# A change to a kernel

A Trainium2 kernel in raw Bass. Each change is traced through the code before it is run; then its result is given, and at the end why.

## The inputs

The reference program's inputs, by name, type and shape:

~~~text
x: float32 [3125, 256]
src: int32 [50000]
dst: int32 [50000]
edge_weight: float32 [50000]
edge_weight_n2: float32 [50000]
L0_gnn_W1: float32 [4, 64, 256]
L0_gnn_a1: float32 [4, 128]
L0_gnn_W2: float32 [256, 256]
L0_gnn_a2: float32 [512]
L1_gnn_gamma: float32 [256]
L1_gnn_beta: float32 [256]
L1_gnn_W_in: float32 [256, 256]
L1_gnn_b_in: float32 [256]
L1_gnn_W_out: float32 [256, 256]
L1_gnn_b_out: float32 [256]
L1_gnn_W_x2i: float32 [512, 512]
L1_gnn_b_x2i: float32 [512]
L1_gnn_W_h2h: float32 [256, 512]
~~~

## The kernel

This version passes the check below. Parts that the changes do not touch are left out, as marked.

~~~python
import concourse.bass as bass
from concourse import mybir
from contextlib import ExitStack, contextmanager
F32, I32, BF16, U32 = mybir.dt.float32, mybir.dt.int32, mybir.dt.bfloat16, mybir.dt.uint32
ALU, ACT, AX = mybir.AluOpType, mybir.ActivationFunctionType, mybir.AxisListType
N, D, E = 3125, 256, 50000
HEADS, HID = 4, 64
TN = 125
NT = N // TN
CH = 128
SH = 14
EC = 392
EP = EC * CH
IQ, IP = 4, 104
NI = IQ * IP
G = 8
NG = NI // G
TURN = 16
RING = 8
# ... lines 20 to 34 stand in the diff
        self.eng, self.sem, self.done, self.here, self.turn, self.per = eng, sem, 0, 0, None, 0
    def step(self, ins):
        ins.then_inc(self.sem, 1)
        self.here += 1
    def wait(self, back=0):
        n = self.done + self.here - back
        self.eng.wait_ge(self.sem, n if self.turn is None else self.turn * self.per + n)
# ... lines 42 to 45 left out
    def loop(self, turns, per):
        self.done, self.here = self.done + self.here, 0
        with self.eng.Fori(0, turns) as i:
            self.turn, self.per = i, per
            yield i
            assert self.here == per, (self.here, per)
        self.turn, self.done, self.here = None, self.done + turns * per, 0
# ... lines 53 to 87 left out
def build(nc, x, src, dst, edge_weight, edge_weight_n2, W1, a1, W2, a2, gamma, beta,
          W_in, b_in, W_out, b_out, W_x2i, b_x2i, W_h2h, out):
    ctx = ExitStack()
    with ctx:
        held = []
        def sem(name):
            held.append(nc.alloc_semaphore(name=name))
            return held[-1]
# ... lines 96 to 98 left out
                def _(pool):
                    nc.clear_and_free_semaphores(held)
            held.clear()
        def fence(block, name, engines=("sync", "scalar", "tensor", "vector")):
            s_here = sem(name)
            for which in engines:
                def program(eng):
                    eng.drain().then_inc(s_here, 1)
# ... lines 107 to 109 left out
        def sb(name, shape, dt=F32, scope=ctx):
            return scope.enter_context(nc.sbuf_tensor(name, shape, dt))
        def dram(name, shape, dt=F32):
            return nc.dram_tensor(name, shape, dt, kind="Internal").ap()
        rec_half = dram("rec_half", (EP, 4))
        rec_dst = dram("rec_dst", (EP, 4))
        row_local = dram("row_local", (NI * CH,), BF16)
        row_other = dram("row_other", (NI * CH,), BF16)
        tile_tab = dram("tile_tab", (NI,), I32)
# ... lines 119 to 125 stand in the diff
        col = sb("col", [128, 128])
        item_no = sb("item_no", [128, IQ])
        ident = sb("ident", [128, 128])
# ... lines 129 to 131 left out
        KD = D // 128
        x_sb = sb("x_sb", [TN, NT, D])
        x_flat = x_sb[:].rearrange("p t d -> p (t d)")
# ... lines 135 to 146 stand in the diff
                    "weight": sb(name + "_weight", [128, NI]), "tiles": sb(name + "_tiles", [1, NI], I32)}
        it_d = item_arrays("dst")
        high = sb("high", [128, NI])
        same_f = sb("same_f", [IP, IQ * CH])
        same_b = sb("same_b", [IP, IQ * CH])
# ... lines 152 to 163 left out
        def scatter(name, pool, rec, to, first, last, ready=None):
            s_stage, s_turn = sem(name + "_stage"), sem(name + "_turn")
            s_free = [sem(name + f"_free{h}") for h in range(2)]
            flat = rec[:].rearrange("p j f -> p (j f)")
            def half(g, r, h, first_use):
                if not first_use:
                    pool.wait_ge(s_free[h], r * (16 * SH))
                at = (g * 2 + h) * SH
                nc.gpsimd.tensor_copy(stage_p[:, h, :], place_i[:, bass.ds(at, SH)]).then_inc(s_stage, 1)
                nc.gpsimd.tensor_copy(stage_r[:, h, :, :].rearrange("p a f -> p (a f)"),
                                      flat[:, bass.ds(at * 4, SH * 4)]).then_inc(s_stage, 1)
                pool.wait_ge(s_stage, r * 4 + (2 * h + 2))
                pool.sem_inc(s_turn, 1)
                for k in range(SH):
                    nc.gpsimd.indirect_dma_start(to, bass.IndirectOffsetOnAxis(ap=stage_p[:, h, k:k + 1], axis=0),
                                                 stage_r[:, h, k, :], None).then_inc(s_free[h], 16)
# ... lines 180 to 184 left out
            for h in range(2):
                pool.wait_ge(s_free[h], (last - first) * 16 * SH)
# ... lines 187 to 202 left out
        def rank(name, tmp):
            digit, equal, run, place, tot, cnt, incl, off = tmp
            s_tot, s_sum, s_turn = sem(name + "_tot"), sem(name + "_sum"), sem(name + "_turn")
            def vector(dve, c, rec, low, buckets):
# ... lines 207 to 210 left out
                dve.drain().then_inc(s_tot, 1)
# ... lines 212 to 223 left out
                with c.loop(buckets // 2, 6) as i:
# ... lines 225 to 232 left out
                    dve.sem_inc(s_turn, 1)
                    take(0)
                    c.wait(0)
                    dve.sem_inc(s_turn, 1)
# ... lines 237 to 245 left out
            def tensor(pe, buckets):
                pe.wait_ge(s_tot, 1)
                nc.tensor.matmul(bank[0][:, 0:buckets], below[:], tot[:, 0:buckets], start=True, stop=True)
                nc.tensor.matmul(bank[0][:, 128:128 + buckets], ones[:], tot[:, 0:buckets], start=True, stop=True)
# ... lines 250 to 255 stand in the diff
            wgt_s = sb("wgt_s", [128, EC], F32, scope)
            wgt_d = sb("wgt_d", [128, EC], F32, scope)
            place_i = sb("place_i", [128, EC], I32, scope)
            stage_p = sb("stage_p", [128, 2, SH], I32, scope)
            stage_r = sb("stage_r", [128, 2, SH, 4], F32, scope)
            digit = sb("digit", [128, EC], F32, scope)
            equal = sb("equal", [128, 3, EC], F32, scope)
            run = sb("run", [128, 2, EC], F32, scope)
            place = sb("place", [128, EC], F32, scope)
# ... lines 265 to 270 left out
            s_iota, s_x, s_pad, s_in, s_c = (sem(k) for k in ("iota", "in_x", "pad", "in_edges", "order_c"))
            s_w, s_rd, s_recd, s_fl, s_fm, s_wt = (sem(k) for k in ("in_w", "rec_d_out", "rec_d_made", "falls_v", "falls_m", "w_trans"))
            s_blank = sem("blank")
            s_zero = nc.alloc_semaphore(name="back_zero")
            with nc.Block() as block:
                @block.sync
                def _(sp):
# ... lines 278 to 282 left out
                    for t, a, shift in ((dst_i, dst, 0), (next_i, dst, 1), (src_i, src, 0), (wgt_d, edge_weight, 0),
                                        (wgt_s, edge_weight_n2, 0)):
                        for lo, hi in ((0, even), (even, full)):
                            sp.dma_start(t[lo:hi, :], a[shift + lo * EC:shift + hi * EC].rearrange("(p j) -> p j", j=EC)).then_inc(s_in, 16)
                        sp.dma_start(t[full:full + 1, 0:rest - shift],
                                     a[shift + full * EC:E].rearrange("(o j) -> o j", o=1)).then_inc(s_in, 16)
                    sp.dma_start(x_sb[:], x.rearrange("(t p) d -> p t d", p=TN)).then_inc(s_x, 16)
                    with nc.allow_non_contiguous_dma(reason="a few hundred words"):
                        for i, (W, a, heads) in enumerate(((W1.rearrange("h o i -> (h o) i"), a1, HEADS),
# ... lines 292 to 295 left out
                            for half in range(2):
                                for h in range(heads):
                                    for k in range(KD):
                                        lo, hi = max(h * hid, k * 128), min((h + 1) * hid, (k + 1) * 128)
                                        if lo < hi:
                                            sp.dma_start(a_blk[i][lo - k * 128:hi - k * 128, k, half * heads + h:half * heads + h + 1],
                                                         a[h:h + 1, half * hid + lo - h * hid:half * hid + hi - h * hid].rearrange("o n -> n o")).then_inc(s_w, 16)
                                            loads += 1
                    sp.wait_ge(s_recd, 1)
                    sp.dma_start(rec_dst.rearrange("(p j) f -> p j f", p=128), rec_d[:]).then_inc(s_rd, 16)
                    sp.wait_ge(s_rd, 16)
                    sp.wait_ge(s_x, 16)
                    sp.wait_ge(s_w, 16 * loads)
                    sp.sem_inc(s_wt, 1)
                @block.gpsimd
                def _(pool):
# ... lines 312 to 318 stand in the diff
                    v = nc.vector
                    for t in a_blk:
# ... lines 321 to 326 left out
                    v.drain().then_inc(s_pad, 1)
                    v.memset(ones[:], 1.0)
                    v.memset(eps[:], EPS)
# ... lines 330 to 335 stand in the diff
                    c.wait()
                    v.drain().then_inc(s_recd, 1)
                    c(v.tensor_tensor(equal[:, 0, :], dst_i[:], next_i[:], ALU.is_gt))
                    c(v.tensor_reduce(falls[:], equal[:, 0, :], AX.X, ALU.add))
                    v.drain().then_inc(s_fl, 1)
                    sort_digit(c, rec_d, digit, False)
                    count_all(c, digit, equal, tot, NT)
                    c.wait()
                    v.drain().then_inc(s_fl, 1)
# ... lines 345 to 349 left out
                def _(pe):
# ... lines 351 to 355 left out
                    for i, heads in enumerate((HEADS, 1)):
                        for k in range(KD):
                            for m in range(KD):
                                nc.tensor.transpose(bank[2 + 3 * i + k][:, m * 128:(m + 1) * 128], w_nat[i][:, m, k * 128:(k + 1) * 128], ident[:])
# ... lines 360 to 362 left out
                                                 a_blk[i][:, m, 0:2 * heads], start=(m == 0), stop=(m == KD - 1))
                    pe.drain().then_inc(s_wt, 1)
# ... lines 365 to 373 stand in the diff
                            nc.scalar.activation(w_aug[i][:, k, 0:D], bank[2 + 3 * i + k][:, 0:D], ACT.Copy)
                            nc.scalar.activation(w_aug[i][:, k, D:D + 2 * heads], bank[4 + 3 * i][:, k * 2 * heads:(k + 1) * 2 * heads], ACT.Copy)
            end_stage()
            rec_u = rec_d
            s_c, s_pl, s_sc, s_re = (sem(k) for k in ("sort_c", "sort_places", "sort_scattered", "sort_reload"))
            passes = [rank(f"rank{i}", tmp) for i in range(2)]
            with nc.Block() as block:
                @block.vector
                def _(dve):
                    flag = dve.value_load(disorder[0:1, 0:1], min_val=0, max_val=1)
                    with dve.If(flag != 0):
                        c = Chain(dve, s_c)
                        for i in range(2):
                            if i:
                                dve.wait_ge(s_re, 16)
                            passes[i][0](dve, c, rec_u, i == 0, TN if i == 0 else NT)
                            dve.drain().then_inc(s_pl, 1)
                            dve.wait_ge(s_sc, i + 1)
                @block.tensor
                def _(pe):
                    flag = pe.value_load(disorder[0:1, 0:1], min_val=0, max_val=1)
                    with pe.If(flag != 0):
                        for i in range(2):
                            passes[i][1](pe, TN if i == 0 else NT)
                @block.gpsimd
                def _(pool):
                    flag = pool.value_load(disorder[0:1, 0:1], min_val=0, max_val=1)
                    with pool.If(flag != 0):
                        for i in range(2):
                            pool.wait_ge(s_pl, i + 1)
                            scatter(f"sort{i}", pool, rec_u, rec_dst if i else rec_half, 0, EC // (2 * SH))
                            pool.sem_inc(s_sc, 1)
                @block.sync
                def _(sp):
                    flag = sp.value_load(disorder[0:1, 0:1], min_val=0, max_val=1)
                    with sp.If(flag != 0):
# ... lines 410 to 418 stand in the diff
            start, end, sc, ec, n, ib, dl, tmp = t25
            ge = sb(name + "_ge", [IP, IQ, NT], F32, scope)
# ... lines 421 to 423 left out
            tcol_i = sb(name + "_tcol_i", [IP, IQ], I32, scope)
            jcol_i = sb(name + "_jcol_i", [IP, IQ], I32, scope)
            rows = sb(name + "_rows", [IP, IQ, CH * 4], F32, scope)
            loc = sb(name + "_loc", [IP, IQ, CH], F32, scope)
            oth = sb(name + "_oth", [IP, IQ, CH], F32, scope)
            wg = sb(name + "_wg", [IP, IQ, CH], F32, scope)
            hi = sb(name + "_hi", [IP, IQ, CH], F32, scope)
            lo = sb(name + "_lo", [IP, IQ, CH], F32, scope)
            loc_b = sb(name + "_loc_b", [IP, IQ, CH], BF16, scope)
            lo_b = sb(name + "_lo_b", [IP, IQ, CH], BF16, scope)
            prev = sb(name + "_prev", [IP, 2], F32, scope)
            whole = sb(name + "_whole", [IP, 2], F32, scope)
            s_c, s_j, s_rows, s_t, s_tl, s_rw, s_tr, s_ed, s_b = (sem(name + k) for k in (
                "_c", "_j", "_rows", "_t", "_tl", "_rw", "_tr", "_ed", "_b"))
            f = rows[:].rearrange("p q (s f) -> p q s f", f=4)
            key = f[:, :, :, 0]
# ... lines 440 to 520 left out
            def _(sp):
                sp.wait_ge(s_tl, 48)
            @block.tensor
            def _(pe):
                pe.wait_ge(s_rw, 1)
                for b, t in enumerate((loc, oth, wg, hi)):
                    for q in range(IQ):
                        nc.tensor.transpose(bank[b][:, q * IP:(q + 1) * IP], t[:, q, :], ident[0:IP, 0:IP])
                pe.drain().then_inc(s_tr, 1)
        def row_stats(block, name, done=None):
            s_c, s_v, s_q = sem(name + "_c"), sem(name + "_v"), sem(name + "_q")
# ... lines 532 to 554 left out
            def _(act):
                act.wait_ge(s_v, 1)
                nc.scalar.activation(rstd[:], rstd[:], ACT.Sqrt, bias=eps[0:TN, :]).then_inc(s_q, 1)
        def project(block, scope, name, srcs, weights, bias, width, func, finish, store, prepare=None, act_ahead=None):
            K = KD * srcs
            s_input, s_turned, s_cols, s_product, s_taken, s_c = (sem(name + k) for k in ("_h", "_tr", "_ht", "_z", "_zc", "_c"))
# ... lines 561 to 570 left out
                def _(dve):
                    dve.sem_inc(s_input, 2)
                    prepare(dve, Chain(dve, s_c), flow)
# ... lines 574 to 618 left out
            def _(sp):
                for b in range(2):
                    sp.sem_inc(s_stored[b], 16)
                alternate(sp, NT, lambda n, b, r: store(sp, n, b, flow))
                for b in range(2):
                    sp.wait_ge(s_stored[b], 16 + 16 * ((NT + 1 - b) // 2))
# ... lines 625 to 639 left out
            def _(dve):
                c = Chain(dve, s_c)
                d4 = d_part[:, 0:NT * 3 * heads].rearrange("p (t m h) -> p m t h", m=3, h=heads)
                for k in range(3):
                    for t, o in ((s_tab[:, 0:heads * NT], s_part[:, k, 0:heads * NT]),
                                 (d_tab[:, 0:heads * NT].rearrange("p (t h) -> p t h", h=heads), d4[:, k])):
                        c(nc.vector.tensor_copy(o, t))
                        if k < 2:
                            c(nc.vector.tensor_tensor(t, t, o, ALU.subtract))
        def edge_softmax(block, scope, name, H):
            s_selected, s_looked, s_summed, s_c = (sem(name + k) for k in ("_sel", "_look", "_sum", "_c"))
            WAYS = 4
# ... lines 652 to 666 left out
            def _(sp):
                sp.sem_inc(s_selected, WAYS)
                def load(n, b, r):
                    sp.wait_ge(s_selected, n + 1)
                    sp.dma_start(rows_l[:, b, :], rows_of(row_local, n)).then_inc(s_rows[b], 16)
                    sp.dma_start(rows_o[:, b, :], rows_of(row_other, n)).then_inc(s_rows[b], 16)
                staggered(sp, NG, ((load, 0),), ways=WAYS)
# ... lines 674 to 765 left out
            def _(act):
                act.wait_ge(s_turned, 1)
                for h in range(H):
                    nc.scalar.activation(e_t[:, h, :], bank[h][0:IP, :], ACT.Copy)
                act.drain().then_inc(s_terms, 1)
# ... lines 771 to 806 left out
            def _(act):
                if H == 1:
                    nc.scalar.activation(w_all[:, 0:NI].unsqueeze(1), e_all[:], ACT.Exp)
                else:
                    w5 = w_all[:].rearrange("e (n h) -> e h n", h=H + 1)
                    nc.scalar.activation(w5[:, 0:H, :], e_all[:], ACT.Exp)
                    nc.scalar.activation(w5[:, H, :], it_d["weight"][:], ACT.Copy)
        def aggregate(name, table, it, W, into, weight=None, heads=1, beside=None):
            RB = TURN if heads == 1 else 2 * TURN
# ... lines 816 to 822 left out
            with ExitStack() as scope:
# ... lines 824 to 827 left out
                with nc.Block() as block:
# ... lines 829 to 852 left out
                    def _(act):
# ... lines 854 to 857 left out
                        def scale(n, k, r):
# ... lines 859 to 861 left out
                            for h in range(HH):
                                last = nc.scalar.activation(scaled[:, k % RING, h * HID:(h + 1) * HID], rows[:, k, h * HID:(h + 1) * HID],
# ... lines 864 to 910 left out
                    def _(dve):
# ... lines 912 to 933 left out
                        def tiles_of(n):
                            return nc.values_load_multi_w_load_instructions(
                                it["tiles"][0:1, bass.ds(n, TURN)], engines=[mybir.EngineType.DVE], min_val=0, max_val=NT - 1,
                                skip_runtime_bounds_check_because="the items' tiles are sums of at most NT marks, less one")[1]
# ... lines 938 to 951 left out
                        at = (turns - 1) * RB
# ... lines 953 to 959 left out
                    def _(pe):
                        def product(i, k):
# ... lines 962 to 965 left out
                            if heads == 1:
                                pe.wait_ge(s_rows[k], i * 16 + 16)
                                nc.tensor.matmul(o[:, 0:W], sel[:, k % RING, :], rows[:, k, 0:W], start=True, stop=True).then_inc(s_product, 1)
# ... lines 969 to 973 left out
                        if other is None:
                            with pe.Fori(0, turns) as i:
                                for k in range(RB):
                                    product(i, k)
                        else:
                            def pair(j, begin=False, end=False):
                                for b in range(2):
                                    for k in range(RB):
# ... lines 982 to 984 left out
                                        if not (begin and b == 0):
                                            other.close_part(pe, j * 2 + (b - 1), 1 - b, j + (b - 1), k)
                            other.begin(pe)
                            pair(0, begin=True)
                            with pe.Fori(1, turns // 2 - 1) as j:
# ... lines 990 to 1055 stand in the diff
            if isinstance(n, int) and n == 0:
                act.wait_ge(s_norm, 1)
            act.wait_ge(flow.s_turned, n + 1)
            nc.scalar.activation(flow.hbuf[:, b, :], x_flat[:, bass.ds(n * D, D)], ACT.Relu, scale=rstd[:, bass.ds(n, 1)],
                                 bias=shift[:, bass.ds(n, 1)]).then_inc(flow.s_input, 1)
        with ExitStack() as scope:
# ... lines 1062 to 1077 stand in the diff
                fence(block, "f4")
                with ExitStack() as inner:
                    edge_softmax(block, inner, "es1", HEADS)
            held.append(s_zero)
            end_stage()
        W = WA
        aggregate("ag1", z_tab, it_d, W, acc[0:TN, :], heads=HEADS)
        with ExitStack() as scope:
# ... lines 1086 to 1089 left out
            s_mn, s_ex = sem("s_mn"), sem("s_ex")
            def prep_elu(dve, c, flow):
                v = nc.vector
                a3 = acc[0:TN, :].rearrange("p (t w) -> p t w", w=W)
# ... lines 1094 to 1116 left out
                def _(pool):
                    send_back("bk2", pool, part1, part2)
# ... lines 1119 to 1140 left out
        s_rc, s_c, s_p, s_p2, s_v, s_q, s_w, s_h = (sem("bn" + k) for k in ("_rc", "_c", "_p", "_p2", "_v", "_q", "_w", "_h"))
        s_blank, s_turn_w, s_fold = sem("bn_blank"), sem("bn_turn_w"), sem("bn_fold")
        with ExitStack() as scope:
# ... lines 1144 to 1149 left out
            with nc.Block() as block:
# ... lines 1151 to 1176 left out
                def _(pool):
                    nc.gpsimd.memset(b_cols[:], 0.0)
                    nc.gpsimd.memset(third[:, 0:2], 0.0)
                    nc.gpsimd.memset(third[:, 2:3], 1.0)
                    nc.gpsimd.memset(hb_all[:, :, D:HW], 1.0)
                    pool.drain().then_inc(s_blank, 1)
                    send_back("bk3", pool, part2, ROUNDS)
                @block.tensor
                def _(pe):
                    pe.wait_ge(s_blank, 1)
                    pe.wait_ge(s_turn_w, 1)
                    for i in range(2):
                        for m in range(KD):
                            for k in range(KD):
                                last = nc.tensor.transpose(bank[2 + i][:, (m * KD + k) * 128:(m * KD + k + 1) * 128],
# ... lines 1192 to 1204 left out
                def _(act):
                    for i in range(2):
                        act.wait_ge(s_fold, 2)
                        nc.scalar.activation(w_t[:, i, :], bank[2 + i][:], ACT.Copy).then_inc(s_fold, 1)
                    act.wait_ge(s_fold, 5)
                    for i in range(2):
                        for k in range(KD):
                            nc.scalar.activation(wf[:, i, k, :], bank[4 + 2 * i + k][:], ACT.Copy)
                    nc.scalar.activation(b_f[:], bank[2][0:3, :], ACT.Copy)
                @block.vector
                def _(dve):
                    c = Chain(dve, s_rc)
                    a3 = acc[0:TN, 0:NT * W_].rearrange("p (t w) -> p t w", w=W_)
                    c(nc.vector.tensor_scalar(spread[:], a3[:, :, D], 1e-30, None, ALU.max))
                    c(nc.vector.reciprocal(spread[:], spread[:]))
                    with dve.Fori(0, NT // 5) as i:
                        for k in range(5):
                            t = i * 5 + k
                            xt = x_flat[:, bass.ds(t * D, D)]
                            nc.vector.scalar_tensor_tensor(xt, acc[0:TN, bass.ds(t * W_, D)], spread[:, bass.ds(t, 1)], xt, ALU.mult, ALU.add)
                    c(dve.drain())
                row_stats(block, "st2")
                @block.vector
                def _(dve):
# ... lines 1229 to 1245 left out
                    dve.drain().then_inc(s_v, 1)
# ... lines 1247 to 1255 left out
                def _(act):
                    for i in range(PARTS):
                        o = hb3[:, i * PT:(i + 1) * PT, 0:D]
                        act.wait_ge(s_n, i + 1)
                        nc.scalar.activation(o, o, ACT.Relu).then_inc(s_a, 1)
                    for i in range(PARTS):
                        act.wait_ge(s_n, PARTS + i + 1)
                        nc.scalar.activation(sq[:, i * PT:(i + 1) * PT, :], hb3[:, i * PT:(i + 1) * PT, 0:D], ACT.Square).then_inc(s_a, 1)
                    act.wait_ge(s_v, 1)
                    nc.scalar.activation(vec[:, 3, :], vec[:, 3, :], ACT.Sqrt, bias=eps[0:TN, :]).then_inc(s_q, 1)
                @block.tensor
                def _(pe):
                    for j, (t, done) in enumerate(((hb3, s_p), (sq, s_p2))):
                        for i in range(PARTS):
                            pe.wait_ge(s_a, j * PARTS + i + 1)
                            for k in range(i * PT, (i + 1) * PT):
                                last = nc.tensor.matmul(bank[j][0:TN, 0:D], ones[0:TN, 0:TN], t[:, k, 0:D], start=(k == 0), stop=(k == NT - 1))
                        last.then_inc(done, 1)
            end_stage()
        class Beside:
            steps = 2 * KD + 1
            first_part, first_close = 2, 2
            def place(self, block, scope):
                name = "base"
                self.block_in = sb(name + "_block", [128, 2, NB * TN], F32, scope)
# ... lines 1281 to 1285 left out
                self.s_spread, self.s_summed, self.s_turned, self.s_cols, self.s_product, self.s_taken, self.s_bounds = (
                    sem(name + k) for k in ("_spr", "_sum", "_tr", "_cols", "_prod", "_res", "_bnd"))
                self.s_block, self.s_h, self.s_stored = ([sem(name + f"_{k}{b}") for b in range(2)] for k in ("blk", "h", "w"))
                @block.sync
                def _(sp):
                    for b in range(2):
                        sp.sem_inc(self.s_stored[b], 16)
# ... lines 1293 to 1299 stand in the diff
                    def store(m, b, r):
                        sp.wait_ge(self.s_taken, m + 2)
                        sp.dma_start(gate_tab[bass.ds(m * TN, TN), :], self.res[:, b, :]).then_inc(self.s_stored[b], 16)
                    staggered(sp, NT, ((load, 2), (store, 0)))
                    for b in range(2):
# ... lines 1305 to 1311 stand in the diff
                nc.vector.memset(self.total[:, HW + 1:HW + 2], 1.0)
            def free(self, act):
                for s in (self.s_summed, self.s_cols, self.s_taken):
                    act.sem_inc(s, 1)
# ... lines 1316 to 1327 left out
                act.wait_ge(self.s_stored[b], r * 16 + 16)
                nc.scalar.activation(self.res[:, b, :], bank[7][0:TN, :], ACT.Copy).then_inc(self.s_taken, 1)
# ... lines 1330 to 1336 stand in the diff
                    return
                k -= self.first_part
                if k == 0:
                    pe.wait_ge(self.s_block[b], r * 16 + 16)
                    pe.wait_ge(self.s_summed, m + 1)
                for t in range(k * NB // slots, (k + 1) * NB // slots):
                    high = TN if t < NT else 128
                    last = nc.tensor.matmul(bank[4][0:TN, 0:HW], self.block_in[0:high, b, t * TN:(t + 1) * TN], hb[0:high, t * HW:(t + 1) * HW],
                                            start=(t == 0), stop=(t == NB - 1))
                    if t == NB - 1:
                        last.then_inc(self.s_spread, 1)
            def close_part(self, pe, m, b, r, k):
                if k == self.first_close:
# ... lines 1350 to 1352 left out
                    for j in range(2 * KD):
                        rows = self.total[:, j * 128:(j + 1) * 128] if j < KD else self.h_rows[:, b, (j - KD) * 128:(j - KD + 1) * 128]
                        nc.tensor.transpose(bank[6][:, j * TN:(j + 1) * TN], rows, ident[0:TN, 0:TN])
                    nc.tensor.transpose(bank[5][0:3, 0:TN], self.total[:, D:D + 3], ident[0:TN, 0:TN]).then_inc(self.s_turned, 1)
# ... lines 1357 to 1361 left out
                if 0 <= j < 2 * KD:
                    weights = wf[:, 1, j, :] if j < KD else w_h[:, j - KD, :]
                    last = nc.tensor.matmul(bank[7][0:TN, :], self.cols[:, j, :], weights, start=False, stop=(j == 2 * KD - 1))
                    if j == 2 * KD - 1:
                        last.then_inc(self.s_product, 1)
        aggregate("ag3", h_tab, it_d, D, acc[0:TN, 0:NT * D], weight=it_d["weight"], beside=Beside())
        with ExitStack() as scope:
            rows = sb("gru_rows", [TN, 2, D], F32, scope)
            cols = sb("gru_cols", [128, 2, KD, TN], F32, scope)
            base = sb("gru_base", [TN, 2, 2 * D], F32, scope)
# ... lines 1372 to 1374 left out
            s_input, s_turned, s_cols, s_product, s_total, s_gate, s_state, s_out, s_c = (sem("gru" + k) for k in (
                "_in", "_tr", "_cols", "_prod", "_sum", "_gate", "_fin", "_out", "_c"))
            s_loaded, s_stored = ([sem(f"gru_{k}{b}") for b in range(n)] for k, n in (("load", 2), ("store", 4)))
            with nc.Block() as block:
                @block.sync
                def _(sp):
                    for b in range(4):
                        sp.sem_inc(s_stored[b], 16)
# ... lines 1383 to 1392 left out
                def _(pool):
                    def residual(n, b, r):
                        pool.wait_ge(s_state, n + 3)
                        nc.gpsimd.tensor_tensor(outb[:, b, :], outb[:, b, :], x_flat[:, bass.ds(n * D, D)], ALU.add).then_inc(s_out, 1)
                    staggered(pool, NT, ((residual, 0),), ways=4)
                @block.tensor
                def _(pe):
                    pe.sem_inc(s_turned, 2)
                    pe.sem_inc(s_product, 2)
                    def turn(n, b, r):
                        pe.wait_ge(s_input, n + 1)
                        pe.wait_ge(s_cols, n + 1)
                        for k in range(KD):
                            last = nc.tensor.transpose(bank[b][:, k * TN:(k + 1) * TN], rows[:, b, k * 128:(k + 1) * 128], ident[0:TN, 0:TN])
                        last.then_inc(s_turned, 1)
                    def product(n, b, r):
                        pe.wait_ge(s_cols, n + 3)
                        pe.wait_ge(s_total, n + 1)
                        for k in range(KD):
                            last = nc.tensor.matmul(bank[2 + b][0:TN, :], cols[:, b, k, :], wf[:, 0, k, :], start=(k == 0), stop=(k == KD - 1))
# ... lines 1413 to 1415 left out
                def _(act):
                    act.sem_inc(s_gate, 2)
                    def gates(n, b, r):
                        act.wait_ge(s_total, n + 3)
                        act.wait_ge(s_state, n + 1)
                        nc.scalar.activation(gate[:, b, 0:D], total[:, b, 0:D], ACT.Sigmoid)
                        nc.scalar.activation(gate[:, b, D:2 * D], total[:, b, D:2 * D], ACT.Tanh).then_inc(s_gate, 1)
                    def bring(n, b, r):
                        act.wait_ge(s_turned, n + 1)
                        nc.scalar.activation(rows[:, b, :], acc[0:TN, bass.ds(n * D, D)], ACT.Copy).then_inc(s_input, 1)
                    staggered(act, NT, ((gates, 0), (bring, 3)))
# ... lines 1427 to 1468 left out
~~~

## The check

Each version is built for the chip and then run in the instruction-level simulator with its race detector on. The run must end, and the outputs must be finite and agree with the reference within bounds. A version can fail by a data race, a semaphore race, a deadlock, NaN or inf, wrong values, a read of memory that it has not written, or a refusal by the build. The simulator fills memory that was never written with NaN and refuses most reads of bytes that still belong to an earlier tile.

## Change 1, to the kernel above

~~~diff
--- before.py
+++ after.py
@@ -20,15 +20,15 @@
 LEAD = 4
 HW = D + 1
 WA = D + HEADS + 1
-WAYS_B = 4
-NB = NT + WAYS_B
-STEPS_B = EC // WAYS_B
-HALF_B = 7
+NB = NT + (EC + 127) // 128
+BP = EC // 4
+HALF_B = 28
+DUMP = NT * 128 * NB * TN
 PAD_KEY = 4000.0
 BIG = 1e30
 ROUND = 12582912.0
 EPS = 1e-5
-assert EC % WAYS_B == 0 and STEPS_B % (2 * HALF_B) == 0 and NT * 128 * NB * TN < 1 << 24
+assert EC % (2 * HALF_B) == 0 and EC % 8 == 0 and BP <= 128 and DUMP + 128 < 1 << 24
 assert NI >= EC + NT - 1 and EC % (2 * SH) == 0 and EP >= E
 class Chain:
     def __init__(self, eng, sem):
@@ -119,7 +119,8 @@
         edge_tab = dram("edge_tab", (2, IP))
         z_tab, z2_tab = dram("z_tab", (N, D)), dram("z2_tab", (N, D))
         h_tab = dram("h_tab", (N, D))
-        back = dram("back", (NT * 128 * NB * TN, 1))
+        back = dram("back", (DUMP + 128, 1))
+        first_tab = dram("first_tab", (EC,), I32)
         gate_tab = dram("gate_tab", (N, 2 * D))
         bank = [ctx.enter_context(nc.psum_tensor(f"bank{i}", [128, 512], F32)) for i in range(8)]
         part = sb("part", [128, 1])
@@ -135,12 +136,12 @@
         acc = sb("acc", [128, NT * WA])
         w_aug = [sb(f"w_aug{i}", [128, KD, D + 2 * HEADS]) for i in range(2)]
         cnt_d = sb("cnt_d", [128, NT])
-        rec_d = sb("rec_d", [128, EC, 4])
-        back_at = sb("back_at", [128, STEPS_B, WAYS_B], I32)
-        back_w = sb("back_w", [128, STEPS_B, WAYS_B])
-        stage_bp = sb("stage_bp", [128, 2, HALF_B * WAYS_B], I32)
-        stage_bw = sb("stage_bw", [128, 2, HALF_B * WAYS_B])
-        first_i = sb("first_i", [128, WAYS_B], I32)
+        back_at = sb("back_at", [128, EC], I32)
+        back_w = sb("back_w", [128, EC])
+        stage_bp = sb("stage_bp", [128, 2, HALF_B], I32)
+        stage_bw = sb("stage_bw", [128, 2, HALF_B])
+        first_i = sb("first_i", [128, NB - NT], I32)
+        upto = sb("upto", [128, 128])
         disorder = sb("disorder", [1, 1], I32)
         def item_arrays(name):
             return {"local": sb(name + "_local", [128, NI]), "index": sb(name + "_index", [128, NI], I32),
@@ -250,6 +251,7 @@
                 pe.drain().then_inc(s_sum, 1)
             return vector, tensor
         with ExitStack() as scope:
+            rec_d = sb("rec_d", [128, EC, 4], F32, scope)
             src_i = sb("src_i", [128, EC], I32, scope)
             dst_i = sb("dst_i", [128, EC], I32, scope)
             next_i = sb("next_i", [128, EC], I32, scope)
@@ -312,7 +314,7 @@
                     for t, pattern, per in ((part, [[0, 1]], 1), (col, [[1, 128]], 0), (item_no, [[1, IQ]], IQ)):
                         nc.gpsimd.iota(t[:], pattern, base=0, channel_multiplier=per,
                                        allow_small_or_imprecise_dtypes=True).then_inc(s_iota, 1)
-                    nc.gpsimd.memset(acc[:, 0:NB * TN], 0.0).then_inc(s_blank, 1)
+                    nc.gpsimd.memset(acc[:, 0:NB * TN // 5], 0.0).then_inc(s_blank, 1)
                 @block.vector
                 def _(dve):
                     c = Chain(dve, s_c)
@@ -330,6 +332,7 @@
                     dve.wait_ge(s_iota, 3)
                     c(v.tensor_scalar(ident[:], col[:], part[:], None, ALU.is_equal))
                     c(v.tensor_scalar(below[:], col[:], part[:], None, ALU.is_gt))
+                    c(v.tensor_scalar(upto[:], col[:], part[:], None, ALU.is_le))
                     dve.wait_ge(s_in, 240)
                     for k, t in enumerate((dst_i, src_i, wgt_d, wgt_s)):
                         c.step(v.tensor_copy(rec_d[:, :, k], t[:]))
@@ -365,9 +368,11 @@
                 @block.scalar
                 def _(act):
                     act.wait_ge(s_blank, 1)
+                    act.wait_ge(s_in, 240)
+                    act.wait_ge(s_x, 16)
                     for k in range(NT):
-                        nc.scalar.dma_start(back[k * (128 * NB * TN):(k + 1) * (128 * NB * TN), :].rearrange("(p r) o -> p (r o)", p=128),
-                                            acc[:, 0:NB * TN]).then_inc(s_zero, 16)
+                        nc.scalar.dma_start(back[k * (128 * NB * TN):(k + 1) * (128 * NB * TN), :].rearrange("(p a r) o -> p a (r o)", p=128, a=5),
+                                            acc[:, 0:NB * TN // 5].unsqueeze(1).to_broadcast([128, 5, NB * TN // 5])).then_inc(s_zero, 16)
                     act.wait_ge(s_wt, 2)
                     for i, heads in enumerate((HEADS, 1)):
                         for k in range(KD):
@@ -410,9 +415,6 @@
                         sp.wait_ge(s_sc, 1)
                         sp.dma_start(rec_u[:], rec_half.rearrange("(p j) f -> p j f", p=128)).then_inc(s_re, 16)
                         sp.wait_ge(s_re, 16)
-                        sp.wait_ge(s_sc, 2)
-                        sp.dma_start(rec_u[:], rec_dst.rearrange("(p j) f -> p j f", p=128)).then_inc(s_re, 16)
-                        sp.wait_ge(s_re, 32)
             end_stage()
         def items(block, scope, name, recs, counts, it):
             t25 = [sb(f"{name}_b{i}", [128, NT], F32, scope) for i in range(8)]
@@ -990,66 +992,149 @@
                                 pair(j)
                             pair(turns // 2 - 1, end=True)
                 end_stage()
-        part1, part2, ROUNDS = 3, 5, STEPS_B // (2 * HALF_B)
-        def back_places(pool, scope):
-            bd, bt, ba, be, bs = (sb(k, [128, EC], F32, scope) for k in ("bk_d", "bk_t", "bk_a", "bk_e", "bk_s"))
-            own = sb("bk_own", [128, WAYS_B], F32, scope)
-            base = sb("bk_base", [128, 1], F32, scope)
-            c = Chain(pool, sem("bk_places"))
-            g = nc.gpsimd
+        part1, part2, ROUNDS = 3, 6, EC // (2 * HALF_B)
+        def back_cells(block, scope, ready):
+            brow = sb("bk_row", [BP, 4 * CH * 4], F32, scope)
+            bd, bt, ba, be, bs, bk = (sb(k, [BP, 4 * CH], F32, scope) for k in ("bk_d", "bk_t", "bk_a", "bk_e", "bk_s", "bk_k"))
+            own, turn, firsts = (sb(k, [BP, 4], F32, scope) for k in ("bk_own", "bk_turn", "bk_firsts"))
+            firsts_i = sb("bk_firsts_i", [BP, 4], I32, scope)
+            key, cell, seen = (sb(k, [128, EC], F32, scope) for k in ("bk_key", "bk_cell", "bk_seen"))
+            match = sb("bk_match", [128, 8, CH], F32, scope)
+            s_row, s_c, s_pre, s_fi, s_tr, s_ev, s_rows, s_match, s_sums = (sem("bk_" + k) for k in (
+                "row_in", "pool_c", "pre", "fi", "tr", "ev", "rows", "match", "sums"))
             row = NB * TN
-            def runs(t):
-                return t.rearrange("p (q s) -> p q s", q=WAYS_B)
-            def tiles_of(o, t):
-                c(g.tensor_scalar(o[:], t[:], 1.0 / TN, -0.496, ALU.mult, ALU.add))
-                c(g.tensor_scalar(o[:], o[:], ROUND, ROUND, ALU.add, ALU.subtract))
-            c(g.tensor_scalar(bd[:], rec_d[:, :, 0], float(N - 1), None, ALU.min))
-            tiles_of(bt, bd)
-            c(g.tensor_scalar(ba[:], bd[:], float(row), None, ALU.mult))
-            c(g.tensor_scalar(bt[:], bt[:], -float(row * TN - TN), None, ALU.mult))
-            c(g.tensor_tensor(ba[:], bt[:], ba[:], ALU.add))
-            c(g.tensor_copy(first_i[:], runs(bd[:])[:, :, 0]))
-            c(g.tensor_tensor(runs(be[:]), runs(bd[:]), runs(bd[:])[:, :, 0:1].to_broadcast([128, WAYS_B, STEPS_B]), ALU.subtract))
-            c(g.tensor_scalar(be[:], be[:], 1.0, -1.0, ALU.min, ALU.mult))
-            c(g.tensor_scalar(be[:], be[:], 1.0, None, ALU.add))
-            c(g.tensor_scalar(base[:], part[:], float(row), float(NT * TN), ALU.mult, ALU.add))
-            c(g.tensor_scalar(own[:], col[:, 0:WAYS_B], float(TN), base[:], ALU.mult, ALU.add))
-            c(g.tensor_tensor(runs(bs[:]), own[:].unsqueeze(2).to_broadcast([128, WAYS_B, STEPS_B]), runs(ba[:]), ALU.subtract))
-            c(g.tensor_tensor(bs[:], bs[:], be[:], ALU.mult))
-            c(g.tensor_tensor(ba[:], ba[:], bs[:], ALU.add))
-            c(g.tensor_scalar(bs[:], rec_d[:, :, 1], float(N - 1), None, ALU.min))
-            tiles_of(bt, bs)
-            c(g.tensor_scalar(bt[:], bt[:], float(128 * row - TN), None, ALU.mult))
-            c(g.tensor_tensor(bs[:], bt[:], bs[:], ALU.add))
-            c(g.tensor_tensor(ba[:], ba[:], bs[:], ALU.add))
-            c(g.tensor_copy(back_at[:].rearrange("p s q -> p q s"), runs(ba[:])))
-            c(g.tensor_copy(back_w[:].rearrange("p s q -> p q s"), runs(rec_d[:, :, 3])))
+            f = brow[:].rearrange("p (q s f) -> p q s f", q=4, f=4)
+            def chunks(t):
+                return t[:].rearrange("p (q s) -> p q s", q=4)
+            @block.sync
+            def _(sp):
+                sp.dma_start(brow[:], rec_dst.rearrange("(i s) f -> i (s f)", s=4 * CH)).then_inc(s_row, 16)
+            @block.gpsimd
+            def _(pool):
+                c = Chain(pool, s_c)
+                g = nc.gpsimd
+                def floor(o, t, per, less):
+                    c(g.tensor_scalar(o, t, 1.0 / per, -less, ALU.mult, ALU.add))
+                    c(g.tensor_scalar(o, o, ROUND, ROUND, ALU.add, ALU.subtract))
+                c(g.memset(first_i[:], 0))
+                floor(turn[:], item_no[0:BP, :], 128, 0.498)
+                c(g.tensor_scalar(turn[:], turn[:], float(TN - 128 * row), None, ALU.mult))
+                c(g.tensor_scalar(own[:], item_no[0:BP, :], float(row), float(NT * TN), ALU.mult, ALU.add))
+                c(g.tensor_tensor(own[:], own[:], turn[:], ALU.add))
+                pool.wait_ge(s_row, 16)
+                c(g.tensor_scalar(chunks(bd), f[:, :, :, 0], float(N - 1), None, ALU.min))
+                c(g.tensor_scalar(chunks(bs), f[:, :, :, 1], float(N - 1), None, ALU.min))
+                c(g.tensor_scalar(bk[:], bd[:], float(N), None, ALU.mult))
+                c(g.tensor_tensor(bk[:], bk[:], bs[:], ALU.add))
+                floor(bt[:], bd[:], TN, 0.496)
+                c(g.tensor_scalar(ba[:], bd[:], float(row), None, ALU.mult))
+                c(g.tensor_scalar(bt[:], bt[:], -float(row * TN - TN), None, ALU.mult))
+                c(g.tensor_tensor(ba[:], bt[:], ba[:], ALU.add))
+                c(g.tensor_copy(firsts[:], chunks(bd)[:, :, 0]))
+                c(g.tensor_copy(firsts_i[:], firsts[:]))
+                c(g.tensor_tensor(chunks(be), chunks(bd), firsts[:].unsqueeze(2).to_broadcast([BP, 4, CH]), ALU.subtract))
+                c(g.tensor_scalar(be[:], be[:], 1.0, -1.0, ALU.min, ALU.mult))
+                c(g.tensor_scalar(be[:], be[:], 1.0, None, ALU.add))
+                c(g.tensor_tensor(chunks(bt), own[:].unsqueeze(2).to_broadcast([BP, 4, CH]), chunks(ba), ALU.subtract))
+                c(g.tensor_tensor(bt[:], bt[:], be[:], ALU.mult))
+                c(g.tensor_tensor(ba[:], ba[:], bt[:], ALU.add))
+                floor(bt[:], bs[:], TN, 0.496)
+                c(g.tensor_scalar(bt[:], bt[:], float(128 * row - TN), None, ALU.mult))
+                c(g.tensor_tensor(bs[:], bt[:], bs[:], ALU.add))
+                c(g.tensor_tensor(ba[:], ba[:], bs[:], ALU.add))
+                pool.drain().then_inc(s_pre, 1)
+                pool.dma_start(first_tab.rearrange("(i q) -> i q", q=4), firsts_i[:]).then_inc(s_fi, 16)
+                pool.wait_ge(s_fi, 16)
+                for t in range(NB - NT):
+                    n = min(128, EC - t * 128)
+                    pool.dma_start(first_i[0:n, t:t + 1], first_tab[t * 128:t * 128 + n].rearrange("(p o) -> p o", o=1)).then_inc(s_fi, 16)
+                pool.wait_ge(s_fi, 16 + 16 * (NB - NT))
+            def vector(dve):
+                c = Chain(dve, sem("bk_vc"))
+                v = nc.vector
+                def by_chunk(t, b):
+                    return t[:].rearrange("e (i q) -> e q i", q=4), bank[b][:, 0:EC].rearrange("e (q i) -> e q i", q=4)
+                dve.sem_inc(s_match, 2)
+                dve.sem_inc(s_sums, 2)
+                dve.wait_ge(s_tr, 1)
+                v.tensor_copy(*by_chunk(key, 6)).then_inc(s_ev, 1)
+                v.tensor_copy(*by_chunk(cell, 7)).then_inc(s_ev, 1)
+                dve.wait_ge(s_tr, 2)
+                v.tensor_copy(*by_chunk(back_w, 6)).then_inc(s_ev, 1)
+                dve.wait_ge(s_ev, 3)
+                def matches(n, i):
+                    for b in range(2):
+                        at = n * 2 + b
+                        dve.wait_ge(s_rows, at + 1)
+                        dve.wait_ge(s_sums, at + 1)
+                        for k in range(4):
+                            j = n * 8 + (b * 4 + k)
+                            last = v.scalar_tensor_tensor(match[:, b * 4 + k, :], bank[6 + b][:, k * CH:(k + 1) * CH], key[:, bass.ds(j, 1)],
+                                                          upto[:], ALU.is_equal, ALU.mult, accum_out=seen[:, bass.ds(j, 1)])
+                        last.then_inc(s_match, 1)
+                for lo, hi in ((0, part1 * 2 * HALF_B), (part1 * 2 * HALF_B, EC)):
+                    with dve.Fori(lo // 8, hi // 8 - lo // 8) as i:
+                        matches(i, i)
+                    dve.wait_ge(s_sums, hi // 4 + 2)
+                    c(v.tensor_copy(back_w[:, lo:hi], bank[1][:, lo:hi]))
+                    c(v.tensor_scalar(seen[:, lo:hi], seen[:, lo:hi], 1.0, None, ALU.is_equal))
+                    c(v.scalar_tensor_tensor(cell[:, lo:hi], cell[:, lo:hi], -float(DUMP), seen[:, lo:hi], ALU.add, ALU.mult))
+                    c(v.tensor_scalar(back_at[:, lo:hi], cell[:, lo:hi], float(DUMP), None, ALU.add))
+                    dve.drain().then_inc(ready, 1)
+            def tensor(pe):
+                def by_part(t, b):
+                    for q in range(4):
+                        nc.tensor.transpose(bank[b][:, q * BP:(q + 1) * BP], t[:, q, :], ident[0:BP, 0:BP])
+                def rows(g, b):
+                    pe.wait_ge(s_match, g + 1)
+                    for k in range(4):
+                        last = nc.tensor.transpose(bank[6 + b][:, k * CH:(k + 1) * CH], key[:, bass.ds(g * 4 + k, 1)].to_broadcast([128, CH]), ident[:])
+                    last.then_inc(s_rows, 1)
+                def sums(g, b):
+                    pe.wait_ge(s_match, g + 3)
+                    for k in range(4):
+                        j = g * 4 + k
+                        last = nc.tensor.matmul(bank[1][:, bass.ds(j, 1)], match[:, b * 4 + k, :], back_w[:, bass.ds(j, 1)], start=True, stop=True)
+                    last.then_inc(s_sums, 1)
+                pe.wait_ge(s_pre, 1)
+                by_part(chunks(bk), 6)
+                by_part(chunks(ba), 7)
+                pe.drain().then_inc(s_tr, 1)
+                pe.wait_ge(s_ev, 1)
+                by_part(f[:, :, :, 3], 6)
+                pe.drain().then_inc(s_tr, 1)
+                pe.wait_ge(s_ev, 3)
+                rows(0, 0)
+                with pe.Fori(0, EC // 8 - 1) as i:
+                    for b in range(2):
+                        rows(i * 2 + (b + 1), 1 - b)
+                        sums(i * 2 + b, b)
+                rows(EC // 4 - 1, 1)
+                sums(EC // 4 - 2, 0)
+                sums(EC // 4 - 1, 1)
+            return vector, tensor
         def send_back(name, pool, first, last):
             s_stage, s_turn = sem(name + "_stage"), sem(name + "_turn")
-            s_sent = [sem(name + f"_sent{q}") for q in range(WAYS_B)]
-            at_flat = back_at[:].rearrange("p s q -> p (s q)")
-            w_flat = back_w[:].rearrange("p s q -> p (s q)")
-            wide = HALF_B * WAYS_B
-            def half(g, r, h, begin):
-                at = (g * 2 + h) * wide
-                nc.gpsimd.tensor_copy(stage_bp[:, h, :], at_flat[:, bass.ds(at, wide)]).then_inc(s_stage, 1)
-                nc.gpsimd.tensor_copy(stage_bw[:, h, :], w_flat[:, bass.ds(at, wide)]).then_inc(s_stage, 1)
+            s_free = [sem(name + f"_free{h}") for h in range(2)]
+            def half(g, r, h, first_use):
+                if not first_use:
+                    pool.wait_ge(s_free[h], r * (16 * HALF_B))
+                at = (g * 2 + h) * HALF_B
+                nc.gpsimd.tensor_copy(stage_bp[:, h, :], back_at[:, bass.ds(at, HALF_B)]).then_inc(s_stage, 1)
+                nc.gpsimd.tensor_copy(stage_bw[:, h, :], back_w[:, bass.ds(at, HALF_B)]).then_inc(s_stage, 1)
                 pool.wait_ge(s_stage, r * 4 + (2 * h + 2))
-                for s in range(HALF_B):
-                    for q in range(WAYS_B):
-                        k = s * WAYS_B + q
-                        if not (begin and h == 0 and s == 0):
-                            pool.wait_ge(s_sent[q], r * (32 * HALF_B) + 16 * (h * HALF_B + s))
-                        pool.sem_inc(s_turn, 1)
-                        nc.gpsimd.indirect_dma_start(back, bass.IndirectOffsetOnAxis(ap=stage_bp[:, h, k:k + 1], axis=0),
-                                                     stage_bw[:, h, k:k + 1], None, compute_op=ALU.add).then_inc(s_sent[q], 16)
+                pool.sem_inc(s_turn, 1)
+                for k in range(HALF_B):
+                    nc.gpsimd.indirect_dma_start(back, bass.IndirectOffsetOnAxis(ap=stage_bp[:, h, k:k + 1], axis=0),
+                                                 stage_bw[:, h, k:k + 1], None).then_inc(s_free[h], 16)
             for h in range(2):
                 half(first, 0, h, True)
-            with pool.Fori(1, last - first) as r:
-                for h in range(2):
-                    half(r + first, r, h, False)
-            for q in range(WAYS_B):
-                pool.wait_ge(s_sent[q], (last - first) * 32 * HALF_B)
+            if last - first > 1:
+                with pool.Fori(1, last - first) as r:
+                    for h in range(2):
+                        half(r + first, r, h, False)
+            for h in range(2):
+                pool.wait_ge(s_free[h], (last - first) * 16 * HALF_B)
         def norm_step(act, n, b, flow):
             if isinstance(n, int) and n >= NT:
                 return
@@ -1062,16 +1147,18 @@
             with nc.Block() as block:
                 s_norm = sem("norm")
                 row_stats(block, "st1", s_norm)
-                @block.gpsimd
-                def _(pool):
-                    back_places(pool, scope)
+                s_cells = sem("cells")
+                cells_v, cells_t = back_cells(block, scope, s_cells)
                 with ExitStack() as inner:
                     project(block, inner, "pr1", 1, w_aug[0], None, D + 2 * HEADS, ACT.Copy, attention_finish(HEADS),
                             table_store(z_tab), act_ahead=norm_step)
                     items(block, inner, "id", rec_dst, cnt_d, it_d)
+                block.tensor(cells_t)
+                block.vector(cells_v)
                 @block.gpsimd
                 def _(pool):
                     pool.wait_ge(s_zero, 16 * NT)
+                    pool.wait_ge(s_cells, 1)
                     send_back("bk1", pool, 0, part1)
                 fence(block, "f3")
                 split_tables(block, "sp1", HEADS)
@@ -1293,7 +1380,7 @@
                     def load(m, b, r):
                         if not (isinstance(m, int) and m < 2):
                             sp.wait_ge(self.s_spread, m - 1)
-                        sp.dma_start(self.block_in[:, b, :], back.rearrange("(p r) o -> p (r o)", r=NB * TN)[bass.ds(m * 128, 128), :]).then_inc(self.s_block[b], 16)
+                        sp.dma_start(self.block_in[:, b, :], back[0:DUMP, :].rearrange("(p r) o -> p (r o)", r=NB * TN)[bass.ds(m * 128, 128), :]).then_inc(self.s_block[b], 16)
                         if not (isinstance(m, int) and m < 2):
                             sp.wait_ge(self.s_turned, m)
                         sp.dma_start(self.h_rows[:, b, :], h_tab[bass.ds(m * TN, TN), :]).then_inc(self.s_h[b], 16)
@@ -1305,7 +1392,7 @@
                         sp.wait_ge(self.s_stored[b], 16 + 16 * ((NT + 1 - b) // 2))
                 return self
             def bounds(self, pool):
-                for q in range(WAYS_B):
+                for q in range(NB - NT):
                     nc.gpsimd.indirect_dma_start(hb[:, (NT + q) * HW:(NT + q) * HW + D], None, h_tab,
                                                  bass.IndirectOffsetOnAxis(ap=first_i[:, q:q + 1], axis=0)).then_inc(self.s_bounds, 16)
             def ready(self):
@@ -1330,7 +1417,7 @@
             def begin(self, pe):
                 pe.sem_inc(self.s_turned, 1)
                 pe.sem_inc(self.s_product, 1)
-                pe.wait_ge(self.s_bounds, 16 * WAYS_B)
+                pe.wait_ge(self.s_bounds, 16 * (NB - NT))
             def spread_part(self, pe, m, b, r, k, per):
                 slots = per - self.first_part
                 if k < self.first_part:
~~~

### Trace

1. Hunks in order.
- Constants: NB = 25 + (392+127)//128 = 29, BP = 98, HALF_B = 28, DUMP = 25·128·29·125 = 11,600,000.
- DRAM: `back` grows by 128 rows; `first_tab` is new.
- SBUF: `rec_d` moves into the first scope; `back_at` and `back_w` become [128, 392]; `upto` is new.
- First stage: memset and zeroing of `back` by a five-fold broadcast; two more waits on scalar.
- Sort: the last reload of `rec_u` goes.
- `back_places` becomes `back_cells` (sync, pool, vector, tensor; banks 1, 6, 7; semaphores `bk_*`).
- `send_back` becomes a plain scatter on `s_free`.
- The stage wiring gains `s_cells`. `load` slices `back[0:DUMP]`, and the bounds loops use NB - NT = 4.

2. Asserts: 392 % 56 = 0, 392 % 8 = 0, 98 ≤ 128, and 11,600,128 < 16,777,216. NB is still 29, so `block_in` keeps its shape. The builder's asserts hold.

3. Zeroing: NB·TN = 3625 and 3625 // 5 = 725, exactly. Each chunk of `back` has 464,000 = 128·5·725 elements, and the source repeats 725 zeros five times. A DMA source may repeat under the Trainium skill's DMA page; the destination names each element once. `act.wait_ge(s_blank, 1)` still covers the memset. The 128 extra rows are not zeroed, but `back[0:DUMP, :]` keeps the later load off them.

4. Is `rec_d` used after its scope? `rec_u = rec_d` and the sort programs sit at the scope's indentation. `items` takes `rec_dst`, and the new pool code reads `brow`. No printed reader outlives the scope.

5. The removed reload took `sp.wait_ge(s_sc, 2)` and `s_re` at 32 with it. The vector program still has `dve.wait_ge(s_sc, i + 1)`, pass 1 still finds `s_re` at 16, and `scatter` itself waits for its last writes. Nothing printed depends on the lost waits.

6. Records: EP = 50,176 = 98·512, so `brow` [98, 2048] matches the rearrangement. The pool waits `s_row` ≥ 16 before reading. `pool.drain().then_inc(s_pre, 1)` precedes the PE transposes of `bk`, `ba` and field 3 of `brow`; PE therefore sees written bytes. `firsts_i` goes out, the full 16 is waited for, and four loads return to `first_i`, with n = 128, 128, 128, 8; `memset` of `first_i` fills the rest.

7. Operands: the vector instruction reads one PSUM tensor, with `key` and `upto` in SBUF. No gpsimd operand is in PSUM. Matmul outputs are one fp32 column of bank 1, and the transposes in `rows` fill 512 columns, those in `by_part` 392. Nothing there breaks a stated rule. A space total cannot be formed, since most of this stage's allocations are left out.

8. The matching handshake, first trips. Vector puts `s_match` = 2 and `s_sums` = 2. PE does `rows(0, 0)` at `s_match` ≥ 1, then `rows(1, 1)` at ≥ 2. Vector group 0 needs `s_rows` ≥ 1 and `s_sums` ≥ 1, and raises `s_match` to 3. `sums(0, 0)` waits for 3 and raises `s_sums` to 3. Group 2 reuses the `match` half only at `s_sums` ≥ 3, and `rows(2, 0)` overwrites bank 6 only at `s_match` ≥ 3. The two sides alternate correctly.

9. Can vector read bank 1 while PE writes it? The first segment is columns 0 to 167, groups 0 to 41. Vector waits `s_sums` ≥ 168//4 + 2 = 44, reached by `sums(41, 1)`. The next bank 1 write, `sums(42, 0)`, needs `s_match` ≥ 45, but vector has left it at 44 until it starts group 42 after the copy. The bank is quiet. What evacuated bank 1 in `items` is in left-out lines.

10. What does the second argument of `Fori` mean? In the passing code `pair(0, begin=True)` is followed by `pe.Fori(1, turns // 2 - 1)` and then `pair(turns // 2 - 1, end=True)`. A count would run the last pair twice, so it is an exclusive end. `send_back` agrees: after `half(first, ...)`, `pool.Fori(1, last - first)` must cover r = 1 to last-first-1 for the final wait of (last-first)·16·HALF_B to match. The arguments are start and end.

11. The new loop is `dve.Fori(lo // 8, hi // 8 - lo // 8)`. Segment one is Fori(0, 21): n = 0 to 20, groups 0 to 41, correct. Segment two has lo = 168 and hi = 392, giving Fori(21, 49 - 21) = Fori(21, 28): n = 21 to 27, groups 42 to 55. Groups 56 to 97 (n = 28 to 48) are never matched. As `matches(i, i)` uses n as an absolute index, a start of 21 with an end of 49 is what the columns need.

12. Following it: vector ends with `s_match` = 2 + 56 = 58, then waits `s_sums` ≥ 392//4 + 2 = 100. PE runs `sums(55, 1)` at `s_match` ≥ 58, which brings `s_sums` to 58. Next, `rows(57, 1)` passes at 58, and `sums(56, 0)` needs 59. Only vector raises `s_match`, and vector stands at `s_sums` ≥ 100. Both wait for ever.

13. The dump cell. Every repeated key gets index DUMP, the same on all partitions, and 28 scatters per half are in flight without mutual waits. Repeated pairs in columns 0 to 167 could write it twice during `bk1`, which starts after the first `ready`. The 176 pads would collide in columns 390 and 391, but those are sent only by `bk3`. Whether early columns hold repeats depends on the edges. The Trainium skill's DMA page says one duplicate's write lands, and the cell is never read, so values are unharmed; a detector might report an overlap between separate DMAs.

14. `send_back` rounds: 0–3, 3–6, 6–7. For r = 1 each half waits 16·28 = 448 on its own `s_free`, all earlier increments of that half. The guard skips the empty loop when only one round remains.

15. Weighing: the second vector loop stops 42 groups short on every schedule, leaving PE at 58 against 59 and vector at 58 against 100. The shared dump cell is a possible, data-dependent overlap before it. The forecast is a hang in the cell-matching stage.

Verdict before the run: it deadlocks (chance of passing: 5 in 100).

### Result

The version was refused by the build.

~~~text
AssertionError: a register-held lhsT / LDWEIGHTS address is not supported with float32 operands
  line 1553, in kernel: build(nc, *args, out)
  line 1156, in build: block.tensor(cells_t)
  line 1110, in tensor: rows(i * 2 + (b + 1), 1 - b)
  line 1091, in rows: last = nc.tensor.transpose(bank[6 + b][:, k * CH:(k + 1) * CH], key[:, bass.ds(g * 4 + k, 1)].to_broadcast([128, CH]), ident[:])
~~~

## Trying a fix

The build refuses a float32 stationary operand whose address sits in a register. In `rows`, the operand being transposed, `key[:, bass.ds(g * 4 + k, 1)]`, is the stationary one. `rows(0, 0)` gives it an integer column and builds; line 1110 passes `i * 2 + (b + 1)`, with `i` from the change's `pe.Fori(0, EC // 8 - 1)`, so the column becomes a register. The repair must supply fixed columns: a Python range over the same 48 trips keeps every wait and needs no staging tile. In `sums`, `match` is the stationary operand and already fixed. Behind the refusal stands the fault of steps 11 and 12: `dve.Fori` covers only 21 to 27 in segment two. Starting at 0 and adding `lo // 8` gives 21 to 48.

~~~diff
--- before.py
+++ after.py
@@ -1074,6 +1074,6 @@
                         last.then_inc(s_match, 1)
                 for lo, hi in ((0, part1 * 2 * HALF_B), (part1 * 2 * HALF_B, EC)):
-                    with dve.Fori(lo // 8, hi // 8 - lo // 8) as i:
-                        matches(i, i)
+                    with dve.Fori(0, hi // 8 - lo // 8) as i:
+                        matches(i + lo // 8, i)
                     dve.wait_ge(s_sums, hi // 4 + 2)
                     c(v.tensor_copy(back_w[:, lo:hi], bank[1][:, lo:hi]))
@@ -1106,5 +1106,5 @@
                 pe.wait_ge(s_ev, 3)
                 rows(0, 0)
-                with pe.Fori(0, EC // 8 - 1) as i:
+                for i in range(EC // 8 - 1):
                     for b in range(2):
                         rows(i * 2 + (b + 1), 1 - b)
~~~

All 392 transposes now have fixed stationary addresses, and vector matches all 98 groups, so `s_match` and `s_sums` both reach 100. The cost is 784 unrolled TensorE calls, a larger program. What remains open is the shared `DUMP` cell, which several scatters in flight may write, the room for the later softmax tiles, and any left-out use of banks 1, 6 and 7. These make the outcome close to even. Chance of passing: 48 in 100.

The patched version stopped with an error in the simulator.

~~~text
ValueError: indirect scatter repeats destination indices within one instruction (index: positions) {11600000: [56, 80, 121]} with different data: trn2 keeps one unpredictable writer; destination indices must be unique within an indirect DMA
~~~

### A second try, on top of the first

The first fault is gone: the build now accepts the kernel, and a fault behind it shows in the simulator. One indirect scatter names index 11600000 at positions 56, 80 and 121 with different data. That number is `DUMP`, 25 * 128 * 29 * 125; the positions are partitions of one column. The change's last two lines give every record with `seen` other than 1 the constant `DUMP`, so three repeats in one chunk collide. Step 13 saw the sharing but took it for harmless. The repair needs distinct spare cells within a scatter, and among the 2 * 28 scatters that may be in flight. `part + 128 * (column mod 56)` gives 7168; a reuse waits on `s_free`. Finished `key` columns hold them, since their transposes precede the counted `s_sums`. All values stay below 2^24.

~~~diff
--- before.py
+++ after.py
@@ -29,5 +29,5 @@
 ROUND = 12582912.0
 EPS = 1e-5
-assert EC % (2 * HALF_B) == 0 and EC % 8 == 0 and BP <= 128 and DUMP + 128 < 1 << 24
+assert EC % (2 * HALF_B) == 0 and EC % 8 == 0 and BP <= 128 and DUMP + 256 * HALF_B < 1 << 24
 assert NI >= EC + NT - 1 and EC % (2 * SH) == 0 and EP >= E
 class Chain:
@@ -120,5 +120,5 @@
         z_tab, z2_tab = dram("z_tab", (N, D)), dram("z2_tab", (N, D))
         h_tab = dram("h_tab", (N, D))
-        back = dram("back", (DUMP + 128, 1))
+        back = dram("back", (DUMP + 256 * HALF_B, 1))
         first_tab = dram("first_tab", (EC,), I32)
         gate_tab = dram("gate_tab", (N, 2 * D))
@@ -1079,6 +1079,10 @@
                     c(v.tensor_copy(back_w[:, lo:hi], bank[1][:, lo:hi]))
                     c(v.tensor_scalar(seen[:, lo:hi], seen[:, lo:hi], 1.0, None, ALU.is_equal))
-                    c(v.scalar_tensor_tensor(cell[:, lo:hi], cell[:, lo:hi], -float(DUMP), seen[:, lo:hi], ALU.add, ALU.mult))
-                    c(v.tensor_scalar(back_at[:, lo:hi], cell[:, lo:hi], float(DUMP), None, ALU.add))
+                    wide = 2 * HALF_B
+                    c(v.tensor_scalar(key[:, lo:hi].rearrange("e (g s) -> e g s", s=wide),
+                                      col[:, 0:wide].unsqueeze(1).to_broadcast([128, (hi - lo) // wide, wide]), 128.0, part[:], ALU.mult, ALU.add))
+                    c(v.scalar_tensor_tensor(cell[:, lo:hi], cell[:, lo:hi], -float(DUMP), key[:, lo:hi], ALU.add, ALU.subtract))
+                    c(v.tensor_tensor(cell[:, lo:hi], cell[:, lo:hi], seen[:, lo:hi], ALU.mult))
+                    c(v.scalar_tensor_tensor(back_at[:, lo:hi], cell[:, lo:hi], float(DUMP), key[:, lo:hi], ALU.add, ALU.add))
                     dve.drain().then_inc(ready, 1)
             def tensor(pe):
~~~

Each repeat gets a spare cell of its own among 7168, distinct within a scatter and among those in flight, and records with `seen` equal to 1 keep their cell exactly. No SBUF tile is added; `load` still stops at `DUMP`. The new risk is the overwrite of `key`, which rests on the `s_sums` wait. The later scatters and the final stage have not yet been seen to run, which leaves some doubt. Chance of passing: 70 in 100.

The patched version passed the check.

The run confirms that the patched version passes; it was not run on a chip. The patch cures both reported faults for the check. The rewritten `dve.Fori` had no run alone, and its zero start does not settle step 10. Given up: the PE register loop and the single spare cell; a fixed staging tile might have kept the loop, which was not tried. Corrections: "784 unrolled TensorE calls" counts 16 already outside the loop, so 768; "took it for harmless": step 13 warned of a detector report; "The change's last two lines" are the last two before `dve.drain()` in `vector`, not the last of the change.

## Why change 1 failed

The first rule comes from the build's message; the reason it bites a transpose is the TensorE page's `out = in.T @ identity`, which makes the data the stationary operand. The printed stationary slices of the older PE loops, such as `sel[:, k % RING, :]`, have Python indices, so the rule does not reach them.

The second rule comes from the simulator: destination indices must be unique within one indirect DMA. The Trainium skill's DMA page agrees, as one writer of a repeated row lands. Before the change a run's first destination went to a block of its own, so two partitions of one scatter did not share a cell. The new layout sends every later record of a pair repeated within one column to a shared spare cell. That cell is never loaded, so the check objects to the write itself, not to a value read from it.

On a chip. The build refuses this version, so no program exists and nothing reaches a chip.

The trace in hindsight. Step 7 missed the build's fault: it checked memory spaces and sizes and never asked which PE operand had a register address. Step 2's "The builder's asserts hold" was too wide, since it had checked only the kernel's own asserts on its constants. The printed `rows`, its `Fori` call and the F32 allocation of `key` show the combination.

Steps 11 and 12 recount correctly if `Fori` takes an exclusive end, as step 10 argues. The hang they forecast was never run: the build stopped first, and the patched version changes that loop.

Step 13 came close to the second fault. It named the shared index and the one surviving writer, but looked for an overlap between separate DMAs, whereas the simulator refused a repeat inside one. If the pads share one key, as step 13 takes it, the three positions fit neither pad column, which would repeat over partitions 81 to 127 at least, so they are repeats among the edges. The pads would then repeat `DUMP` in `bk3`, whatever the edges; that was not run. The message speaks of repeats with different data, and the pads' keys and weights are set in lines left out, so a refusal there is not certain. Step 15 called the dump cell a possible overlap and put its weight on the hang, so its forecast named the wrong outcome.

To carry over. When a change puts PE matmuls or transposes in a register loop, find the stationary operand of each (for a transpose, the data) and check whether a float32 one is sliced by the loop register, or by any other register value; this builder refuses that. For any indirect scatter, check that no destination index repeats within one DMA, even if the repeated one is a spare cell that is never read.
